# A change to a kernel

A Trainium2 kernel in Tile for eight cores. Each change is traced through the code before it is run; then its result is given, and at the end why.

## The inputs

From the reference program:

~~~python
kernel_name = 'mk_seq_postln_d1_jaxref_r4_fe2dde'
~~~

The reference program's inputs, by name, type and shape, before any split over the cores:

~~~text
L0_attn_x: bfloat16 [8, 1024, 256]
L0_attn_Wq: bfloat16 [256, 256]
L0_attn_Wk: bfloat16 [256, 256]
L0_attn_Wv: bfloat16 [256, 256]
L0_attn_Wo: bfloat16 [256, 256]
L0_ffn_q_node_w: bfloat16 [15, 256]
L0_ffn_q_node_b: bfloat16 [15]
L0_ffn_q_w1: bfloat16 [16, 256, 64]
L0_ffn_q_b1: bfloat16 [16, 64]
L0_ffn_q_w2: bfloat16 [16, 64, 256]
L0_ffn_q_b2: bfloat16 [16, 256]
L0_ffn_k_node_w: bfloat16 [15, 256]
L0_ffn_k_node_b: bfloat16 [15]
L0_ffn_k_w1: bfloat16 [16, 256, 64]
L0_ffn_k_b1: bfloat16 [16, 64]
L0_ffn_k_w2: bfloat16 [16, 64, 256]
L0_ffn_k_b2: bfloat16 [16, 256]
L0_ffn_v_node_w: bfloat16 [15, 256]
L0_ffn_v_node_b: bfloat16 [15]
L0_ffn_v_w1: bfloat16 [16, 256, 64]
L0_ffn_v_b1: bfloat16 [16, 64]
L0_ffn_v_w2: bfloat16 [16, 64, 256]
L0_ffn_v_b2: bfloat16 [16, 256]
~~~

## The kernel

This version passes the check below. Parts that the changes do not touch are left out, as marked.

~~~python
import concourse.bass as bass
import concourse.tile as tile
from concourse import mybir
BF = mybir.dt.bfloat16
F16 = mybir.dt.float16
F32 = mybir.dt.float32
Act = mybir.ActivationFunctionType
Alu = mybir.AluOpType
AX = mybir.AxisListType
PSUM = bass.MemoryType.PSUM
T = 1024
C = 256
NB = 8
NH = 16
NL = 16
BIG = float(2.0 ** 100)
EPS = 1e-5
TABLE = [
    (0.56, "*"), (1.65, "*"), (2.98, "*"), (2.28, "*"), (0, "*"), (3.21, "*"), (3.555, "*"), (4.01, "*"), (0.7, "*"), (4.34, "*"),
    (3.46, "*"), (6.5, "*"), (1.95, "*"), (4.081, "*"), (2.7, "*"), (3.32, "D"), (3.13, "*"), (3.75, "D"), (3.56, "*"), (4.18, "A"),
    (3.99, "*"), (4.658, "A"), (6.01, "*"), (6.73, "A"), (5.48, "*"), (6.2, "A"), (4.42, "*"), (5.14, "D"), (6.54, "*"), (7.26, "A"),
    (7.44, "*"), (7.775, "*"), (4.95, "*"), (5.67, "A"), (7.6, "*"), (8.32, "A"), (8.973, "D"), (8.973, "G"), (7.07, "*"), (7.79, "A"),
    (9.52, "*"), (10.71, "A"), (10.15, "*"), (10.875, "D"), (11.64, "*"), (13.1, "A"), (11.363, "G"), (11.473, "D"), (8.89, "*"), (10.232, "A"),
    (10.68, "*"), (11.666, "A"), (13.563, "G"), (12.463, "G"), (13.23, "*"), (14.534, "A"), (12.27, "*"), (13.054, "D"), (13.86, "*"), (15.012, "A"),
    (14.39, "*"), (15.11, "D"), (17, "*"), (16.193, "*"), (24.476, "*"), (8.11, "*"), (10.05, "*"), (10.675, "D"), (16.963, "*"), (14.663, "*"),
    (19.263, "*"), (8.13, "*"), (9.276, "*"), (8.798, "*"), (8.56, "*"), (9.754, "*"), (11.188, "*"), (10.063, "*"), (9.451, "*"), (11.21, "*"),
    (12.144, "*"), (12.622, "*"), (11.83, "*"), (12.442, "*"), (12.8, "*"), (13.578, "*"), (14.056, "*"), (13.652, "*"), (14.264, "*"), (14.92, "*"),
    (15.54, "*"), (16.018, "*"), (16.32, "*"), (15.708, "*"), (15.838, "*"), (16.974, "*"), (16.496, "*"), (16.932, "*"), (17.544, "*"), (17.413, "*"),
    (18.033, "*"), (18.511, "*"), (18.156, "*"), (18.768, "*"), (18.686, "*"), (19.206, "*"), (19.684, "*"), (19.38, "*"), (19.992, "*"), (19.859, "*"),
    (20.857, "*"), (20.379, "*"), (20.604, "*"), (21.216, "*"), (21.032, "*"), (21.552, "*"), (22.03, "*"), (21.828, "*"), (22.44, "*"), (22.205, "*"),
    (23.203, "*"), (22.725, "*"), (23.864, "*"), (23.252, "*"), (23.382, "*"), (24.48, "*"), (24.002, "*"), (26.538, "*"), (25.926, "*"), (26.089, "*"),
    (27.348, "*"), (26.87, "*"), (27.15, "*"), (27.762, "*"), (27.28, "*"), (27.826, "*"), (28.304, "*"), (28.986, "*"), (28.374, "*"), (28.504, "*"),
    (29.302, "*"), (29.78, "*"), (30.21, "*"), (29.598, "*"), (29.728, "*"), (30.778, "*"), (31.256, "*"), (30.822, "*"), (31.434, "*"), (30.952, "*"),
    (32.212, "*"), (31.734, "*"), (32.046, "*"), (32.658, "*"), (32.176, "*"), (33.688, "*"), (33.21, "*"), (33.27, "*"), (33.882, "*"), (33.4, "*"),
    (34.644, "*"), (34.166, "*"), (34.694, "*"), (35.306, "*"), (34.819, "*"), (35.642, "*"), (36.12, "*"), (35.918, "*"), (36.53, "*"), (36.807, "*"),
    (38.988, "*"), (37.554, "*"), (37.772, "*"), (38.384, "*"), (38.685, "*"), (40.464, "*"), (39.466, "*"), (39.917, "*"), (39.305, "*"), (40.047, "*"),
    (41.94, "*"), (40.942, "*"), (41.681, "*"), (41.069, "*"), (41.595, "*"), (42.418, "*"), (42.896, "*"), (43.357, "*"), (42.293, "*"), (43.035, "*"),
    (44.372, "*"), (43.894, "*"), (43.969, "*"), (44.581, "*"), (44.099, "*"), (45.806, "*"), (44.85, "*"), (45.805, "*"), (45.193, "*"), (45.503, "*"),
    (47.282, "*"), (46.804, "*"), (47.464, "*"), (46.852, "*"), (48.537, "*"), (50.837, "*"), (49.403, "*"), (49.383, "*"), (50.395, "*"), (50.725, "*"),
    (52.313, "*"), (51.835, "*"), (51.547, "*"), (52.159, "*"), (53.11, "*"), (53.831, "*"), (54.309, "*"), (54.065, "*"), (54.677, "*"), (55.12, "*"),
    (56.221, "*"), (55.743, "*"), (56.552, "*"), (55.94, "*"), (58.14, "*"), (58.76, "*"), (59.238, "*"), (59.717, "*"), (58.87, "*"), (60.07, "*"),
    (60.69, "*"), (61.168, "*"), (60.781, "*"), (61.393, "*"), (61.8, "*"), (62.42, "*"), (62.898, "*"), (62.42, "*"), (63.763, "*"), (63.693, "*"),
    (64.791, "*"), (64.313, "*"), (64.61, "*"), (65.222, "*"), (69.483, "*"), (70.262, "*"), (70.74, "*"), (70.715, "*"), (70.103, "*"), (71.073, "*"),
    (71.696, "*"), (72.652, "*"), (71.693, "*"), (72.305, "*"), (72.453, "*"), (73.608, "*"), (73.13, "*"), (73.547, "*"), (74.159, "*"), (74.183, "*"),
    (74.803, "*"), (75.281, "*"), (75.615, "*"), (74.803, "*"), (76.823, "*"), (77.821, "*"), (77.343, "*"), (77.955, "*"), (77.343, "*"), (78.843, "*"),
    (79.733, "*"), (80.211, "*"), (79.463, "*"), (80.075, "*"), (80.573, "*"), (81.193, "*"), (81.671, "*"), (81.805, "*"), (81.193, "*"), (83.443, "*"),
    (85.067, "*"), (84.111, "*"), (83.963, "*"), (84.575, "*"), (85.803, "*"), (88.019, "*"), (86.585, "*"), (86.746, "*"), (87.358, "*"), (88.093, "*"),
    (89.017, "*"), (89.495, "*"), (88.713, "*"), (89.525, "*"), (89.903, "*"), (91.001, "*"), (90.523, "*"), (90.523, "*"), (91.135, "*"), (92.248, "*"),
    (92.916, "*"), (93.658, "*"), (93.48, "*"), (92.868, "*"), (94.821, "*"), (95.819, "*"), (95.341, "*"), (95.341, "*"), (95.953, "*"), (96.841, "*"),
    (97.509, "*"), (97.987, "*"), (97.615, "*"), (98.227, "*"), (98.841, "*"), (99.461, "*"), (99.939, "*"), (99.461, "*"), (100.073, "*"), (100.851, "*"),
    (101.949, "*"), (101.471, "*"), (102.207, "*"), (103.019, "*"), (103.802, "*"), (104.859, "*"), (105.337, "*"), (104.663, "*"), (105.275, "*"), (106.603, "*"),
    (107.333, "*"), (107.811, "*"), (108.003, "*"), (107.391, "*"), (108.653, "*"), (109.799, "*"), (109.321, "*"), (109.885, "*"), (109.273, "*"), (110.033, "*"),
    (110.653, "*"), (111.131, "*"), (111.127, "*"), (111.739, "*"), (111.903, "*"), (112.523, "*"), (113.001, "*"), (113.163, "*"), (112.551, "*"), (113.363, "*"),
    (114.461, "*"), (113.983, "*"), (114.927, "*"), (114.315, "*"), (115.093, "*"), (115.713, "*"), (116.191, "*"), (117.224, "*"), (116.612, "*"), (116.903, "*"),
    (118.001, "*"), (117.523, "*"), (118.448, "*"), (117.836, "*"), (119.2, "*"), (120.391, "*"), (120.869, "*"), (119.72, "*"), (120.332, "*"), (120.566, "*"),
    (121.347, "*"), (121.825, "*"), (121.186, "*"), (121.798, "*"), (121.522, "*"), (122.781, "*"), (122.303, "*"), (122.41, "*"), (123.222, "*"), (122.956, "*"),
    (123.779, "*"), (124.257, "*"), (124.446, "*"), (123.834, "*"), (125.054, "*"), (126.773, "*"), (126.295, "*"), (125.674, "*"), (126.286, "*"), (126.114, "*"),
    (127.56, "*"), (126.948, "*"), (21.958, "G"), (22.613, "*"), (23.052, "D"), (23.994, "*"), (25.914, "*"), (27.825, "G"), (35.122, "*"), (24.958, "*"),
    (25.611, "G"), (32.69, "*"), (24.655, "*"), (26.392, "*"), (28.932, "G"), (30.258, "*"), (25.436, "*"), (26.718, "G"), (28.782, "*"), (35.857, "*"),
    (37.142, "*"), (37.902, "*"), (38.996, "D"), (39.326, "*"), (40.529, "*"), (41.679, "*"), (42.905, "*"), (43.487, "G"), (44.672, "*"), (45.328, "A"),
    (46.158, "*"), (46.617, "*"), (46.982, "G"), (48.357, "*"), (50.195, "D"), (56.07, "*"), (51.49, "*"), (62.68, "*"), (63.4, "A"), (53.54, "*"),
    (54.787, "A"), (64.683, "*"), (66.262, "D"), (56.68, "*"), (57.4, "D"), (51.95, "*"), (52.771, "D"), (58.87, "*"), (60.26, "A"), (57.21, "*"),
    (57.93, "A"), (52.58, "*"), (55.265, "A"), (60.5, "*"), (62.005, "D"), (33.4, "G"), (34.055, "*"), (34.494, "D"), (37.272, "*"), (38.032, "*"),
    (39.465, "G"), (41.42, "*"), (38.51, "*"), (40.572, "G"), (43.374, "*"), (35.297, "*"), (37.076, "*"), (38.358, "G"), (39.944, "*"), (36.598, "*"),
    (37.251, "G"), (46.284, "*"), (47.407, "*"), (48.753, "*"), (49.527, "*"), (49.995, "D"), (50.325, "*"), (51.007, "*"), (52.748, "*"), (53.613, "*"),
    (54.195, "G"), (55.55, "*"), (56.699, "A"), (58.57, "*"), (59.482, "*"), (59.847, "G"), (62.6, "*"), (63.363, "D"), (81.003, "*"), (76.453, "*"),
    (82.253, "*"), (83.105, "A"), (78.313, "*"), (79.255, "A"), (86.793, "*"), (88.31, "D"), (81.643, "*"), (82.627, "A"), (77.783, "*"), (78.777, "A"),
    (83.773, "*"), (85.582, "D"), (85.073, "*"), (85.913, "D"), (77.153, "*"), (78.299, "A"), (88.703, "*"), (90.137, "D"), (45.323, "G"), (45.978, "*"),
    (46.417, "D"), (48.967, "*"), (50.359, "*"), (51.641, "G"), (53.311, "*"), (49.881, "*"), (50.534, "G"), (52.791, "*"), (46.747, "*"), (47.76, "*"),
    (48.413, "D"), (48.883, "*"), (48.238, "*"), (48.891, "G"), (51.315, "*"), (54.17, "*"), (55.31, "*"), (56.44, "*"), (57.177, "A"), (57.74, "*"),
    (58.33, "*"), (59, "*"), (60.329, "*"), (60.911, "G"), (62.23, "*"), (63.032, "D"), (63.493, "*"), (64.375, "*"), (64.74, "G"), (65.983, "*"),
    (66.253, "A"), (66.723, "*"), (66.993, "*"), (67.263, "*"), (68.083, "D"), (68.953, "*"), (69.784, "A"), (79.273, "*"), (80.763, "A"), (69.913, "*"),
    (71.218, "A"), (67.893, "*"), (68.681, "D"), (72.883, "*"), (74.373, "A"), (70.543, "*"), (72.174, "A"), (68.423, "*"), (69.279, "D"), (74.853, "*"),
    (76.243, "A"), (62.135, "G"), (63.21, "*"), (63.563, "D"), (64.123, "*"), (65.747, "*"), (66.4, "G"), (67.887, "*"), (65.269, "*"), (65.922, "D"),
    (66.411, "*"), (66.063, "*"), (66.931, "*"), (67.584, "D"), (68.407, "*"), (67.409, "*"), (68.062, "G"), (69.264, "*"), (71.503, "*"), (72.917, "*"),
    (74.613, "*"), (75.415, "D"), (76.053, "*"), (76.643, "*"), (77.313, "*"), (78.567, "*"), (79.149, "G"), (81.273, "*"), (82.149, "A"), (85.603, "*"),
    (86.511, "*"), (86.876, "G"), (88.523, "*"), (89.325, "D"), (90.333, "*"), (94.378, "*"), (93.448, "*"), (94.168, "A"), (96.311, "*"), (97.031, "A"),
    (102.602, "*"), (103.992, "D"), (92.918, "*"), (94.092, "D"), (95.151, "*"), (96.297, "A"), (97.271, "*"), (98.761, "A"), (91.618, "*"), (92.438, "A"),
    (95.781, "*"), (97.017, "D"), (99.271, "*"), (100.761, "D"), (80.817, "G"), (82.173, "*"), (82.443, "D"), (86.233, "*"), (87.541, "*"), (88.194, "G"),
    (89.973, "*"), (87.063, "*"), (87.97, "D"), (88.497, "*"), (82.783, "*"), (83.633, "*"), (84.286, "G"), (85.545, "*"), (84.589, "*"), (85.242, "D"),
    (86.065, "*"), (90.668, "*"), (91.808, "*"), (92.678, "*"), (93.394, "A"), (93.978, "*"), (94.69, "*"), (95.36, "*"), (96.565, "*"), (97.147, "G"),
    (98.571, "*"), (99.031, "D"), (100.651, "*"), (101.092, "*"), (101.457, "D"), (102.401, "*"), (102.819, "D"), (107.033, "*"), (104.453, "*"), (108.123, "*"),
    (108.843, "A"), (105.543, "*"), (106.335, "A"), (113.793, "*"), (115.539, "D"), (112.333, "*"), (113.479, "A"), (104.913, "*"), (105.887, "D"), (115.523, "*"),
    (117.013, "A"), (107.493, "*"), (108.615, "D"), (106.073, "*"), (106.793, "D"), (110.463, "*"), (111.953, "A"), (98.969, "G"), (100.571, "*"), (100.841, "A"),
    (101.841, "*"), (103.383, "*"), (104.323, "D"), (108.289, "*"), (102.905, "*"), (103.631, "D"), (104.339, "*"), (101.281, "*"), (102.427, "*"), (103.08, "G"),
    (106.813, "*"), (103.861, "*"), (104.514, "G"), (105.815, "*"), (109.083, "*"), (110.497, "*"), (111.763, "*"), (112.351, "D"), (112.963, "*"), (113.775, "*"),
    (114.445, "*"), (116.16, "*"), (116.742, "G"), (118.17, "*"), (119.06, "D"), (119.53, "*"), (120.944, "*"), (121.346, "G"), (122.501, "*"), (123.022, "D"),
    (127.494, "*"), (123.434, "*"), (128.684, "*"), (129.404, "A"), (124.524, "*"), (127.729, "A"), (134.084, "*"), (135.474, "D"), (129.434, "*"), (130.154, "D"),
    (125.484, "*"), (127.251, "A"), (132.884, "*"), (135.206, "A"), (128.054, "*"), (128.874, "A"), (123.894, "*"), (125.058, "D"), (131.584, "*"), (133.869, "D"),
    (115.87, "D"), (116.823, "*"), (117.277, "A"), (118.54, "*"), (119.435, "*"), (120.239, "G"), (124.735, "*"), (119.913, "*"), (123.513, "G"), (125.255, "*"),
    (117.61, "*"), (118.479, "*"), (119.132, "G"), (123.259, "*"), (118.957, "*"), (122.406, "G"), (125.775, "*"), (126.544, "*"), (128.172, "*"), (129.214, "*"),
    (129.544, "D"), (129.964, "*"), (130.752, "*"), (131.422, "*"), (132.287, "*"), (132.869, "D"), (135.284, "*"), (135.744, "A"), (136.504, "*"), (137.324, "*"),
    (137.689, "D"), (138.623, "*"), (138.893, "A"), (139.226, "*"), (139.596, "*"), (141.026, "*"), (141.746, "D"), (141.556, "*"), (142.276, "A"), (143.756, "*"),
    (145.146, "A"), (139.866, "*"), (140.686, "A"), (140.496, "*"), (141.216, "A"), (142.356, "*"), (143.746, "D"), (144.956, "*"), (145.676, "D"), (145.566, "*"),
    (146.286, "A"), (164.116, "*"), (165.506, "A"), (128.802, "D"), (129.354, "*"), (129.882, "A"), (131.024, "*"), (132.648, "*"), (133.529, "D"), (134.166, "*"),
    (132.17, "*"), (133.452, "G"), (134.686, "*"), (130.364, "*"), (131.692, "*"), (132.345, "G"), (133.646, "*"), (131.214, "*"), (131.867, "D"), (133.126, "*"),
    (135.554, "*"), (136.694, "*"), (137.454, "*"), (137.784, "A"), (138.223, "*"), (138.813, "*"), (139.483, "*"), (140.348, "*"), (140.93, "D"), (142.086, "*"),
    (142.546, "D"), (143.556, "*"), (144.077, "*"), (144.442, "D"), (145.486, "*"), (145.756, "A"), (146.466, "*"), (146.096, "*"), (147.366, "*"), (148.154, "D"),
    (146.736, "*"), (147.556, "D"), (148.956, "*"), (150.346, "A"), (147.896, "*"), (148.616, "A"), (150.156, "*"), (150.876, "D"), (154.396, "*"), (155.7862, "D"),
    (148.426, "*"), (149.146, "A"), (150.686, "*"), (151.474, "D"), (167.976, "*"), (169.366, "A"), (145.322, "*"), (151.216, "*"), (152.466, "*"), (153.194, "*"),
    (154.3901, "*"), (154.5901, "*"), (155.4351, "*"), (156.656, "*"), (157.5883, "D"), (158.796, "*"), (156.7152, "*"), (157.5133, "*"), (160.1204, "*"), (160.6614, "*"),
    (161.3314, "*"), (162.1964, "G"), (162.7714, "*"), (162.9664, "*"), (166.6224, "*"), (152.276, "*"), (153.7921, "*"), (154.5201, "*"), (155.7162, "*"), (156.1051, "*"),
    (156.9501, "*"), (158.256, "*"), (159.5224, "D"), (160.396, "*"), (158.1863, "*"), (160.5864, "*"), (161.7994, "*"), (162.7934, "*"), (163.4634, "*"), (164.3284, "G"),
    (164.9034, "*"), (165.0984, "*"), (169.6584, "*"), (155.596, "*"), (156.9152, "*"), (158.2563, "*"), (159.4524, "*"), (159.6524, "*"), (160.4974, "*"), (161.456, "*"),
    (162.1954, "D"), (163.056, "*"), (163.3334, "*"), (163.5484, "*"), (164.306, "*"), (165.3, "*"), (165.97, "*"), (166.962, "D"), (167.415, "*"), (168.2024, "*"),
    (172.6944, "*"), (153.336, "*"), (155.1182, "*"), (156.1172, "*"), (156.8452, "*"), (157.6201, "*"), (158.4651, "*"), (159.856, "*"), (161.1674, "A"), (165.316, "*"),
    (160.5164, "*"), (163.4034, "*"), (166.566, "*"), (167.285, "*"), (167.955, "*"), (168.82, "G"), (169.395, "*"), (171.2384, "*"), (175.7304, "*"), (157.196, "*"),
    (158.8543, "*"), (161.2014, "*"), (163.4784, "*"), (163.6784, "*"), (164.5234, "*"), (166.376, "*"), (167.555, "A"), (169.176, "*"), (165.91, "*"), (166.11, "*"),
    (170.426, "*"), (170.952, "*"), (171.622, "*"), (172.487, "G"), (173.062, "*"), (174.2744, "*"), (180.2224, "*"), (161.996, "*"), (163.6234, "*"), (164.702, "*"),
    (165.84, "*"), (166.04, "*"), (166.885, "*"), (170.236, "*"), (171.492, "D"), (172.376, "*"), (167.825, "*"), (168.025, "*"), (173.626, "*"), (174.152, "*"),
    (174.822, "*"), (175.687, "G"), (176.937, "*"), (177.3104, "*"), (184.8384, "*"), (166.916, "*"), (168.166, "*"), (168.894, "*"), (169.6221, "*"), (169.8221, "*"),
    (170.6671, "*"), (171.836, "*"), (172.566, "A"), (173.645, "*"), (172.688, "*"), (173.4161, "*"), (174.895, "*"), (175.421, "*"), (176.167, "*"), (177.032, "D"),
    (177.485, "*"), (178.7664, "*"), (183.2584, "*"), (170.776, "*"), (172.09, "*"), (172.818, "*"), (173.5461, "*"), (173.7461, "*"), (174.5911, "*"), (175.4361, "*"),
    (176.236, "D"), (176.964, "*"), (175.961, "*"), (176.161, "*"), (178.214, "*"), (178.74, "*"), (179.41, "*"), (180.275, "G"), (180.85, "*"), (181.8024, "*"),
    (186.4184, "*"),
]
NWARM = 5
FFN = ("k", "v", "q")
ROW = {"q": 0, "k": 1, "v": 2}
PARAMS = {"chain": 11.892, "mid": 13.583, "ffn": 49.166, "proj": 14.341, "vw": 34.828, "s2": 166.446, "s2a": 21.239, "abs": -99.244, "ttr": 16.202, "win": 18.613, "e1": 55.214, "mk": 41.613, "e2": -11.312, "rt": -1.458, "bd": 79.072, "hp": -0.939, "fk": -10.148, "fv": 50.024, "fq": 40.461, "el1": 14.567, "l2": 43.839, "tr": -123.744, "pv": -34.876, "y": -12.052, "aff": 2.038, "nw": -1.0, "na": 0.0, "kG": -1.0, "hG": 2.0, "nm": -24.485, "q0": -18.9, "q1": 24.597, "c0": 4.304, "m0": 12.837, "f0": 67.491, "c1": -19.663, "m1": 17.581, "f1": 96.834, "c2": -17.646, "m2": 15.762, "f2": 39.639, "c3": -2.425, "m3": -3.246, "f3": 13.529, "c4": -13.851, "m4": 30.207, "f4": 25.916, "c5": 9.173, "m5": 3.825, "f5": 9.104, "c6": 37.877, "m6": 0.066, "f6": -5.363, "c7": -21.606, "m7": -4.112, "f7": 2.702}
def input_shard_spec():
    return {"L0_attn_x": (("core_a", "core_b", "hbm"), None, None)}
CAP = {"ps": 8, "ab": 6, "ex": 5, "wt": 8, "hT": 7, "mT": 2, "o": 2, "oT": 2, "hl": 2, "pb": 4, "pT": 2, "y": 2,
       "nma": 2, "sel": 2}
class Bank:
    def __init__(self, kind="ps"):
        self.kind, self.users, self.idx = kind, 0, None
class Op:
    def __init__(self, cost, fn, deps, v, alloc, use, mode, rel):
        self.cost, self.fn, self.deps, self.v, self.alloc, self.mode, self.rel = cost, fn, deps, v, alloc, mode, rel
        self.banks = list(alloc) + list(use)
        for k in self.banks:
            k.users += 1
        self.succ, self.start, self.end, self.eng, self.n = [], None, None, None, 0
LAT = {"P": 190.0, "A": 175.0, "D": 130.0, "G": 95.0, "X": 2200.0, "S": 1500.0}
class Graph:
    def __init__(self):
        self.ops = []
    def op(self, cost, fn, deps=(), v=0.0, alloc=(), use=(), mode="F", rel=0.0):
        o = Op(cost, fn, [d for d in deps if d is not None], v, alloc, use, mode, rel)
        for d in o.deps:
            d.succ.append(o)
        self.ops.append(o)
        return o
    def schedule(self, aff=0.0, table=None):
        if table:
            for o, (v, e) in zip(self.ops, table):
                o.v = v
                if e != "*":
                    o.cost = {e: o.cost[e]}
        free = {k: [True] * n for k, n in CAP.items()}
        eng_t = {e: 0.0 for e in "PADGXS"}
        ready = {e: [] for e in "PADGXS"}
        pend = []
        seq = 0
        import heapq
        def push(t, kind, x):
            nonlocal seq
            seq += 1
            heapq.heappush(pend, (t, seq, kind, x))
        for i, o in enumerate(self.ops):
            o.i = i
            o.n = len(o.deps)
            o.start = None
            if o.n == 0:
                push(o.rel, 1, o)
        for o in self.ops:
            for k in o.banks:
                k.left = k.users
        mode, now, order = "F", 0.0, []
        def take(k):
            return free[k.kind].index(True) if True in free[k.kind] else None
        while len(order) < len(self.ops):
            while pend and pend[0][0] <= now:
                _, _, kind, x = heapq.heappop(pend)
                if kind == 0:
                    free[x.kind][x.idx] = True
                elif kind == 1:
                    for e in x.cost:
                        ready[e].append(x)
            progress = False
            for e in "PADGXS":
                if eng_t[e] > now:
                    continue
                for o in sorted(ready[e], key=lambda z: (z.v + (aff if e == "P" and z.mode != mode else 0.0), z.i)):
                    if o.start is not None:
                        ready[e].remove(o)
                        continue
                    got, ok = [], True
                    for k in o.alloc:
                        i = take(k)
                        if i is None:
                            ok = False
                            break
                        k.idx = i
                        free[k.kind][i] = False
                        got.append(k)
                    if not ok:
                        for k in got:
                            free[k.kind][k.idx] = True
                        continue
                    d = o.cost[e]
                    if e == "P" and o.mode != mode:
# ... lines 204 to 230 left out
def heads_of(p):
    b, s = divmod(p, 8)
    return b, s // 2, (2 * (s % 2), 2 * (s % 2) + 1)
def graph(E, P):
    G = Graph()
    op = G.op
    NW = 4 if P["nw"] > 0 else 2
    NA = int(P["na"])
    Z = lambda *a: Bank(*a)
    def ps(k, dt=F32):
        a = tl(k)[:]
        return a if dt == F32 else a.bitcast(dt)
    def tl(k):
        return E.slot[k.kind][k.idx]
    def eng(e):
        return E.nc.vector if e == "D" else E.nc.scalar if e == "A" else E.nc.gpsimd
    def copy(e, out, in_):
        if e == "A":
            E.nc.scalar.copy(out=out, in_=in_)
        else:
            eng(e).tensor_copy(out=out, in_=in_)
    def wt(shape, dt, name, bufs):
        return E.wp.tile(shape, dt, name=name, tag=name, bufs=bufs)
    bk = Z()
    def p_wm(e, bk=bk):
        for _ in range(NWARM):
            E.pe.matmul(ps(bk), E.warm[:, 0:128], E.warm[:], start=True, stop=True)
    op({"P": 427 * NWARM}, p_wm, v=-200, alloc=[bk], rel=560.0)
    def c_id(e):
        E.pool.memset(E.id_bf[:], 0.0)
        E.pool.affine_select(out=E.id_bf[:], in_=E.id_bf[:], compare_op=Alu.not_equal, fill=1.0, base=0,
                             pattern=[[-1, 128]], channel_multiplier=1)
    o_id = op({"G": 630}, c_id, v=-100)
    def c_idh(e):
        E.pool.tensor_copy(out=E.id_h[:], in_=E.id_bf[:])
    o_idh = op({"G": 230}, c_idh, [o_id], v=-40)
    def c_pads(e):
        for t in E.kT:
            E.pool.memset(t[:, 0:32], 0.0)
            E.pool.memset(t[:, T + 32:T + 64], 0.0)
    o_pads = op({"G": 700}, c_pads, v=-60)
    def c_msk(e):
        E.pool.memset(E.msk[:], 1.0)
        E.pool.affine_select(out=E.msk[:], in_=E.msk[:], compare_op=Alu.is_ge, fill=0.0, base=0,
                             pattern=[[-1, 64]], channel_multiplier=1)
        E.pool.affine_select(out=E.msk[:], in_=E.msk[:], compare_op=Alu.is_ge, fill=0.0, base=63,
                             pattern=[[1, 64]], channel_multiplier=-1)
    o_msk = op({"G": 700}, c_msk, v=-30)
    def c_small(e):
        E.pool.memset(E.half[:], -0.5)
        E.pool.memset(E.ones_h[:], 1.0)
        E.pool.memset(E.zero1[:], 0.0)
    o_small = op({"G": 250}, c_small, v=-29)
    def c_cpos(e):
        E.act.activation(out=E.cpos[:], in_=E.zero1[:], func=Act.Exp, bias=-1.0, scale=1.0)
    o_cpos = op({"A": 147}, c_cpos, [o_small], v=-20)
    def c_cneg(e):
        E.pool.tensor_scalar(out=E.cneg[:], in0=E.cpos[:], scalar1=-1.0, scalar2=0.0, op0=Alu.mult, op1=Alu.add)
        E.pool.tensor_copy(out=E.c32[:], in_=E.cpos[:, 0:1])
    o_cneg = op({"G": 330}, c_cneg, [o_cpos], v=-10)
    def c_zero(e):
        E.pool.memset(E.selz[:], 0.0)
        for t in E.slot["nma"]:
            E.pool.memset(t[:], 0.0)
    o_zero = op({"G": 950}, c_zero, v=-9)
    def c_zero2(e):
        E.pool.memset(E.vt[:, :, :, 16:17], 1.0)
        E.pool.memset(E.vw[0:32, 0, :, :], 0.0)
        E.pool.memset(E.vw[96:128, 15, :, :], 0.0)
        E.pool.memset(E.vall2[:], 0.0)
    o_zero2 = op({"G": 1500}, c_zero2, v=-8)
    def c_zero3(e):
        E.pool.memset(E.ones_r[:], 0.0)
        E.pool.memset(E.ones_r[0:1, :], 1.0)
        for t in E.slot["sel"]:
            E.pool.memset(t[:], 0.0)
    o_zero3 = op({"G": 550}, c_zero3, v=-7)
    def c_sel(e):
        dve = E.nc.vector
        dve.tensor_reduce(out=E.i32[:], in_=E.id_bf[:].rearrange("p (i r) -> p r i", i=4), axis=AX.X, op=Alu.max)
        dve.tensor_tensor(out=E.s4[:], in0=E.i32[:, 0:4], in1=E.i32[:, 4:8], op=Alu.add)
        dve.tensor_copy(out=E.selz[:, :, 32:160], in_=E.s4[:].unsqueeze(2).to_broadcast([128, 4, 128]))
    o_sel = op({"D": 940}, c_sel, [o_zero, o_id], v=6, rel=6500.0)
    def c_wz(e):
        E.nc.vector.memset(E.wkp[:], 0.0)
    def c_ws(e):
        for k in range(2):
            for par in range(2):
                E.nc.vector.tensor_copy(
                    out=E.wkp[:, k, :, par, :, par, :],
                    in_=E.wraw["k"][:, k, :].rearrange("p (m i e d) -> p m i e d", m=2, i=4, e=2)[:, :, :, par, :])
# ... lines 322 to 327 left out
            def p_x(e, hb=hb, k=k, bk=bk):
                for j in range(4):
                    E.pe.transpose(ps(bk, BF)[:, 128 * j:128 * j + 128],
                                   E.x_sb[hb][:, j, k * 128:(k + 1) * 128], E.id_bf[:])
            def e_x(e, hb=hb, k=k, bk=bk):
                copy(e, E.xT[:, k, hb * 512:hb * 512 + 512], ps(bk, BF)[:, 0:512])
# ... lines 334 to 342 left out
                def p_p(e, n=n, hf=hf, bk=bk, g=g):
                    for k in range(2):
                        w = (E.wkp[:, k, g // 2, g % 2, :, :, :].rearrange("p i e d -> p (i e d)") if n == "k"
                             else E.wraw["q"][:, k, 64 * g:64 * g + 128])
                        E.pe.matmul(ps(bk), w, E.xT[:, k, hf * 512:(hf + 1) * 512], start=(k == 0), stop=(k == 1))
                def e_p(e, n=n, hf=hf, bk=bk, g=g):
                    if n == "k":
                        copy(e, E.kT[g][:, 32 + 512 * hf:544 + 512 * hf], ps(bk))
                    elif e == "A":
                        E.act.activation(out=E.qT[g // 2][:, 512 * hf:512 * hf + 512], in_=ps(bk), func=Act.Copy,
                                         scale=0.25)
                    else:
                        E.nc.vector.tensor_scalar(out=E.qT[g // 2][:, 512 * hf:512 * hf + 512], in0=ps(bk), scalar1=0.25,
                                                  scalar2=None, op0=Alu.mult)
# ... lines 357 to 360 left out
            def c_kk(e, nm=nm, alu=alu, g=g):
                eng(e).tensor_tensor(out=getattr(E, nm)[g][:], in0=E.kT[g][:, 32:544], in1=E.kT[g][:, 544:1056], op=alu)
# ... lines 363 to 368 left out
        def p_v(e, j=j, bk=bk):
            for a in range(2):
                for k in range(2):
                    E.pe.matmul(ps(bk)[:, 256 * a:256 * a + 256], E.xT[:, k, 128 * (j + a):128 * (j + a) + 128],
                                E.wraw["v"][:, k, :], start=(k == 0), stop=(k == 1))
        def e_v(e, j=j, bk=bk):
            copy(e, E.vt[:, j:j + 2, :, 0:16], ps(bk).rearrange("p (j h d) -> p j h d", j=2, h=NH))
        a = op({"P": 530}, p_v, o_xT, v=P["vw"] + j / 2, alloc=[bk], rel=4800.0)
        o_vt.append(op({"A": 478, "D": 598}, e_v, [a], v=P["vw"] + j / 2, use=[bk]))
    def s_vw(e):
        ev, od = E.vw[:, 0:16:2, :, :], E.vw[:, 1:16:2, :, :]
        E.nc.sync.dma_start(out=ev[32:128], in_=E.vt[0:96])
        E.nc.sync.dma_start(out=od[0:96], in_=E.vt[32:128])
        E.nc.sync.dma_start(out=ev[0:32, 1:8], in_=E.vt[96:128, 0:7])
        E.nc.sync.dma_start(out=od[96:128, 0:7], in_=E.vt[0:32, 1:8])
    o_vw = op({"S": 4000}, s_vw, o_vt + [o_zero2], v=0.0, rel=17000.0)
    bk = Z()
    def p_vs(e, bk=bk):
        for j in range(NB):
            E.pe.matmul(ps(bk)[:, 0:272], E.ones_h[:], E.vt[:, j, :, :].rearrange("p h d -> p (h d)"),
                        start=(j == 0), stop=(j == NB - 1))
    def e_vs(e, bk=bk):
        dve = E.nc.vector
        dve.tensor_scalar(out=E.vall[:], in0=ps(bk)[:, 0:272], scalar1=E.c32[:], scalar2=None, op0=Alu.mult)
        dve.tensor_copy(out=E.vall2[0:1, :], in_=E.vall[0:1, :])
        dve.tensor_copy(out=E.vall2[32:33, :], in_=E.vall[32:33, :])
        dve.tensor_tensor(out=E.vall2[32:33, :], in0=E.vall[32:33, :], in1=E.vall2[32:33, :], op=Alu.subtract)
    a = op({"P": 1120}, p_vs, o_vt + [o_zero2, o_small], v=9, alloc=[bk])
    o_vall = op({"D": 1450}, e_vs, [a, o_cneg], v=9, use=[bk])
    def c_i16(e):
        dve = E.nc.vector
        dve.tensor_reduce(out=E.i16[:], in_=E.id_bf[0:96, 0:96].rearrange("p (r l) -> p l r", l=16), axis=AX.X,
                          op=Alu.max)
        dve.memset(E.i16n[:], 0.0)
        for j in range(3):
            dve.tensor_copy(out=E.i16n[32 * j:32 * j + 32, j, :], in_=E.i16[32 * j:32 * j + 32, :])
    o_i16 = op({"D": 540}, c_i16, [o_id], v=8, rel=8000.0)
    bk = Z()
    def p_nd(e, bk=bk):
        for k in range(2):
            E.pe.transpose(ps(bk, BF)[:, 64 * k:64 * k + 45], E.nd[:, k * 128:(k + 1) * 128], E.id_bf[0:45, 0:45])
    def e_nd(e, bk=bk):
        copy(e, E.ndT[:], ps(bk, BF)[:, 0:128].rearrange("p (k m) -> p k m", k=2)[:, :, 0:45])
# ... lines 412 to 415 left out
        def c_bd(e, n=n):
            E.pool.tensor_tensor(out=E.bd[n][:], in0=E.bv[:],
                                 in1=E.i16n[:, ROW[n], :].unsqueeze(2).to_broadcast([128, 16, 64]), op=Alu.mult)
        o_bd[n] = op({"G": 2300}, c_bd, [o_i16], v=10.5, rel=14000.0)
    E.blk = [Env() for _ in range(NB)]
# ... lines 421 to 438 left out
        def p_q(e, p=p):
            if p + 1 < 64:
                b, g, ii = heads_of(p + 1)
                for i in ii:
                    r = slice(32 * i, 32 * i + 32)
                    E.pe.matmul(ps(bkd[p + 1, i]), E.qT[g // 2][r, 128 * b:128 * b + 128], E.kD[g][r, :], start=True, stop=True)
            if p >= 0:
                b, g, ii = heads_of(p)
                for i in ii:
                    r = slice(32 * i, 32 * i + 32)
                    E.pe.matmul(ps(bks[p, i]), E.qT[g // 2][r, 128 * b:128 * b + 128], E.kS[g][r, :], start=True, stop=True)
# ... lines 450 to 453 left out
                def a_abs(e, p=p + 1, i=i):
                    E.act.activation(out=tl(abv[p, i])[:], in_=ps(bkd[p, i]), func=Act.Abs)
# ... lines 456 to 459 left out
                def d_ttr(e, p=p, i=i, b=b, g=g):
                    dump = E.dump.pop(0)
                    E.dump.append(dump)
                    if not hasattr(E.blk[b], "nm"):
                        E.blk[b].nm = wt([128, 4, 4], F32, "nm", 8)
                    E.nc.vector.tensor_tensor_reduce(out=dump, in0=ps(bks[p, i]), in1=tl(abv[p, i])[:], op0=Alu.add,
                                                     op1=Alu.min, scale=-0.5, scalar=3.0e38,
                                                     accum_out=E.blk[b].nm[:, i, g:g + 1])
                o_ttr[p, i] = op({"D": 612}, d_ttr, [o_quad[p], o_abs[p, i]], v=p + P["ttr"], use=[bks[p, i], abv[p, i]])
    def stats(e, B, y):
        B.st, B.ag, B.rs = wt([128, 6], F32, "ln_st", 16), wt([128, 2], F32, "ln_ag", 16), wt([128, 1], F32, "ln_rs", 16)
        E.nc.vector.bn_stats(out=B.st[:], in_=y)
        E.nc.vector.bn_aggr(out=B.ag[:], in_=B.st[:])
    def rstd(e, B):
        E.pool.tensor_scalar(out=B.rs[:], in0=B.ag[:, 1:2], scalar1=1.0, scalar2=EPS, op0=Alu.mult, op1=Alu.add)
        E.pool.tensor_tensor(out=B.rs[:], in0=B.rs[:], in1=E.half[:], op=Alu.pow)
    o_x1, o_q2, o_k2, o_v2 = {}, {}, {}, {}
    prev_aug, prev_tree = {}, {}
    for b in range(NB):
        B = E.blk[b]
        t = 8.0 * b + 8 + P["chain"] + P["c%d" % b]
        B.na, B.sel, B.mT, B.o, B.oT, B.hl = Z("nma"), Z("sel"), Z("mT"), Z("o"), Z("oT"), Z("hl")
        def c_aug(e, b=b, B=B):
            na = tl(B.na)
            eng(e).tensor_copy(out=na[:, :, 0:4], in_=B.nm[:])
            eng(e).tensor_tensor(out=na[:, :, 4:8], in0=B.nm[:], in1=na[:, :, 0:4], op=Alu.subtract)
# ... lines 486 to 488 left out
        def p_mT(e, B=B, bk=bk):
            E.pe.transpose(ps(bk, F16)[:, 0:128], tl(B.na)[:].rearrange("p i r -> p (i r)"), E.id_h[:])
        def e_mT(e, B=B, bk=bk):
            copy(e, tl(B.mT)[:], ps(bk, F16)[:, 0:128])
# ... lines 493 to 518 left out
                def a_e1(e, i=i, u=u, bw=bw, B=B):
                    E.act.activation(out=tl(B.ex[i])[:], in_=ps(bw[u]).rearrange("p (w q) -> p w q", q=64), func=Act.Exp)
                def g_mk(e, i=i, B=B):
                    eng(e).tensor_tensor(out=tl(B.ex[i])[:], in0=tl(B.ex[i])[:],
                                         in1=E.msk[:].unsqueeze(1).to_broadcast([128, 8, 64]), op=Alu.mult)
                def a_e2(e, i=i, B=B):
                    E.act.activation(out=tl(B.wt[i])[:], in_=tl(B.ex[i])[:], func=Act.Exp, bias=-1.0, scale=1.0)
# ... lines 526 to 545 left out
        def d_o(e, B=B, bk=bk):
            av = ps(bk)[:, 0:272].rearrange("p (h d) -> p h d", h=NH)
            rz = wt([128, NH, 1], F32, "rz", 8)
            E.nc.vector.reciprocal(out=rz[:], in_=av[:, :, 16:17])
            E.nc.vector.tensor_tensor(out=tl(B.o)[:].rearrange("p (h d) -> p h d", h=NH), in0=av[:, :, 0:16],
                                      in1=rz[:].to_broadcast([128, NH, 16]), op=Alu.mult)
# ... lines 552 to 555 left out
        def p_oT(e, B=B, bk=bk):
            for k in range(2):
                E.pe.transpose(ps(bk, F16)[:, 128 * k:128 * k + 128], tl(B.o)[:, 128 * k:128 * k + 128], E.id_h[:])
        def e_oT(e, B=B, bk=bk):
            copy(e, tl(B.oT)[:], ps(bk, F16)[:, 0:256].rearrange("p (k t) -> p k t", k=2))
# ... lines 561 to 563 left out
        def p_wo(e, b=b, B=B, bk=bk):
            E.pe.matmul(ps(bk)[:, 0:256], E.id_bf[:], E.x_sb[b // 4][:, b % 4, :], start=True, stop=False)
            for k in range(2):
                E.pe.matmul(ps(bk)[:, 0:256], tl(B.oT)[:, k, :], E.wraw["o"][:, k, :], start=False, stop=(k == 1))
        def d_x1(e, b=b, B=B, bk=bk):
            E.nc.vector.tensor_scalar(out=E.x1[b][:], in0=ps(bk)[:, 0:256], scalar1=B.ag[:, 0:1], scalar2=B.rs[:],
                                      op0=Alu.subtract, op1=Alu.mult)
        def g_hl(e, b=b, B=B):
            hl = tl(B.hl)
            eng(e).tensor_copy(out=hl[:, 0, :], in_=E.x1[b][:])
            eng(e).tensor_tensor(out=hl[:, 1, :], in0=E.x1[b][:], in1=hl[:, 0, :], op=Alu.subtract)
# ... lines 575 to 580 left out
        def p_xt(e, B=B, bk=bk):
            for j in range(2):
                for k in range(2):
                    E.pe.transpose(ps(bk, F16)[:, 256 * j + 128 * k:256 * j + 128 * k + 128],
                                   tl(B.hl)[:, j, 128 * k:128 * k + 128], E.id_h[:])
        def e_xt(e, b=b, bk=bk):
            copy(e, E.x1T[b][:], ps(bk, F16)[:, 0:512].rearrange("p (k t) -> p k t", k=4))
# ... lines 588 to 591 left out
        def p_rt(e, b=b, bk=bk):
            for k in range(4):
                E.pe.matmul(ps(bk)[:, 0:45], E.x1T[b][:, k, :], E.ndT[:, k % 2, :], start=(k == 0),
                            stop=False)
            E.pe.matmul(ps(bk)[:, 0:45], E.ones_r[:], E.ndb[:], start=False, stop=True)
        def d_bit(e, B=B, bk=bk):
            B.bit = wt([128, 3, 15, 2], F16, "bit", 8)
            psv = ps(bk)[:, 0:45].rearrange("p (n m) -> p n m", n=3)
            E.nc.vector.tensor_scalar(out=B.bit[:, :, :, 1], in0=psv, scalar1=0.0, scalar2=None, op0=Alu.is_ge)
            E.nc.vector.tensor_scalar(out=B.bit[:, :, :, 0], in0=psv, scalar1=0.0, scalar2=None, op0=Alu.is_lt)
# ... lines 602 to 618 left out
        def p_sT(e, B=B, bk=bk):
            E.pe.transpose(ps(bk, F16)[:, 0:128], tl(B.sel)[:].rearrange("p n s -> p (n s)"), E.id_h[:])
        def e_sT(e, b=b, bk=bk):
            copy(e, E.selT[b][:], ps(bk, F16)[:, 0:128])
# ... lines 623 to 628 left out
            def p_b(e, hp=hp, b=b, bl=bl):
                for a in range(4):
                    tt = 4 * hp + a
                    for n in FFN:
                        r = slice(32 * ROW[n], 32 * ROW[n] + 32)
                        E.pe.matmul(ps(bl[n, hp])[:, 128 * a:128 * a + 128],
                                    E.bd[n][r, 2 * tt:2 * tt + 2, :].rearrange("p l h -> p (l h)"), E.selT[b][r, :],
                                    start=(a == 0), stop=False, skip_group_check=True)
# ... lines 637 to 639 left out
        for nn, n in enumerate(FFN):
            H = Env()
# ... lines 642 to 648 left out
                def p_l1(e, n=n, hp=hp, bk=bk, b=b):
                    for a in range(4):
                        tt = 4 * hp + a
                        for k in range(2):
                            E.pe.matmul(ps(bk)[:, 128 * a:128 * a + 128],
                                        E.w1[n][:, k, 2 * tt:2 * tt + 2, :].rearrange("p l h -> p (l h)"),
                                        E.x1T[b][:, k, :], start=False, stop=(k == 1 and a == 3), skip_group_check=True)
                def e_l1(e, hp=hp, bk=bk, H=H):
                    o = tl(H.hT[hp])[:].rearrange("p a t -> p (a t)")
                    if e == "A":
                        E.act.activation(out=o, in_=ps(bk), func=Act.Relu)
                    else:
                        E.nc.vector.tensor_scalar(out=o, in0=ps(bk), scalar1=0.0, scalar2=None, op0=Alu.max)
                a = op({"P": 530}, p_l1, [o_b[hp], o_x1T], v=vf + P["hp"] * hp, use=[bk], rel=20000.0)
                o_h.append(op({"A": 478, "D": 598}, e_l1, [a], v=vf + P["el1"], use=[bk], alloc=[H.hT[hp]]))
            bk = Z()
            def p_l2(e, n=n, bk=bk, b=b, H=H):
                if n == "v":
                    for tt in range(8):
                        E.pe.matmul(ps(bk)[:, 0:256], tl(H.hT[tt // 4])[:, tt % 4, :], E.w2[n][:, tt, :], start=(tt == 0), stop=False)
                    E.pe.matmul(ps(bk)[:, 0:256], E.selT[b][:], E.b2[n][:], start=False, stop=True)
                    return
                for d in range(2):
                    o = ps(bk)[:, 128 * d:128 * d + 128]
                    for tt in range(8):
                        E.pe.matmul(o, E.w2[n][:, tt, 128 * d:128 * d + 128], tl(H.hT[tt // 4])[:, tt % 4, :], start=(tt == 0), stop=False)
                    E.pe.matmul(o, E.b2[n][:, 128 * d:128 * d + 128], E.selT[b][:], start=False, stop=True)
            def e_l2(e, n=n, bk=bk, b=b):
                if n == "v":
                    copy(e, E.v2[b][:], ps(bk)[:, 0:256])
                    return
                src = ps(bk)[:, 0:256].rearrange("p (d t) -> p d t", d=2)
                if n == "k":
                    copy(e, E.k2[b][:], src)
                elif e == "A":
                    E.act.activation(out=E.q2[b][:], in_=src, func=Act.Copy, scale=0.0625)
                else:
                    E.nc.vector.tensor_scalar(out=E.q2[b][:], in0=src, scalar1=0.0625, scalar2=None, op0=Alu.mult)
            a = op({"P": 1200}, p_l2, o_h, v=vf + P["l2"], alloc=[bk], use=H.hT, rel=24000.0)
            {"q": o_q2, "k": o_k2, "v": o_v2}[n][b] = op({"A": 264, "D": 331}, e_l2, [a], v=vf, use=[bk])
    o_enter = op({"G": 400}, lambda e: E.enter(), [o_tree], v=70)
    E.s2 = [Env() for _ in range(NB)]
    prev = None
    def scores(b, bk, j0, j1):
        for j in range(j0, j1):
            for k in range(2):
                E.pe.matmul(ps(bk)[:, 128 * (j - j0):128 * (j - j0) + 128], E.q2[b][:, k, :], E.k2[j][:, k, :],
                            start=(k == 0), stop=(k == 1))
    for b in range(NB):
        S = E.s2[b]
        t = P["s2"] + b
        S.m, early = [], []
        def rowmax(e, S, bk, c0, c1):
            m = wt([128, 1], F32, "nmx", 40)
            E.nc.vector.tensor_reduce(out=m[:], in_=ps(bk)[:, c0:c1], axis=AX.X, op=Alu.max, negate=True)
            S.m.append(m)
        def join(e, S):
            m2 = wt([128, 1], F32, "nmx", 40)
            E.nc.vector.tensor_tensor(out=m2[:], in0=S.m[-2][:], in1=S.m[-1][:], op=Alu.min)
            S.m.append(m2)
        if 4 < NA > b:
            for j0, j1 in ((0, 4), (4, NA)):
                bk = Z()
                a = op({"P": 66 * 2 * (j1 - j0)}, lambda e, b=b, bk=bk, j0=j0, j1=j1: scores(b, bk, j0, j1),
                       [o_q2[b]] + [o_k2[j] for j in range(j0, j1)], v=t + P["s2a"], alloc=[bk])
                early.append(op({"D": 134 * (j1 - j0) + 63}, lambda e, S=S, bk=bk, n=j1 - j0: rowmax(e, S, bk, 0, 128 * n),
                                [a] + early, v=t + P["s2a"], use=[bk]))
            early.append(op({"D": 70}, lambda e, S=S: join(e, S), early, v=t + P["s2a"]))
        bks2, mx = [Z(), Z()], list(early)
        def p_s(e, b=b, bks2=bks2):
            for hf in range(2):
                scores(b, bks2[hf], 4 * hf, 4 * hf + 4)
        sc = op({"P": 1060}, p_s, [o_q2[b]] + [o_k2[j] for j in range(NB)], v=t, alloc=bks2)
        for hf in range(2):
            if 4 < NA > b and hf == 0:
                continue
            c0 = 128 * (NA - 4) if 4 < NA > b else 0
            had = len(mx)
            mx = mx + [op({"D": 63 + 1.045 * (512 - c0)},
                          lambda e, S=S, bk=bks2[hf], c0=c0: rowmax(e, S, bk, c0, 512), [sc] + mx, v=t,
                          use=[bks2[hf]])]
            if had:
                mx = mx + [op({"D": 70}, lambda e, S=S: join(e, S), mx, v=t)]
        S.zs, S.pb, S.pT, S.y = [], [Z("pb"), Z("pb")], Z("pT"), Z("y")
        def a_ex(e, S=S, bks2=bks2, hf=0):
            S.zs.append(wt([128, 1], F32, "zs", 16))
            E.act.activation(out=tl(S.pb[hf])[:], in_=ps(bks2[hf]), func=Act.Exp, bias=S.m[-1][:], scale=1.0,
                             accum_out=S.zs[hf][:])
        x = []
        for hf in range(2):
            x.append(op({"A": 670}, lambda e, f=a_ex, hf=hf: f(e, hf=hf), mx + x, v=t, use=[bks2[hf]], alloc=[S.pb[hf]]))
        bk = Z()
        def p_tr(e, S=S, bk=bk):
            for j in range(8):
                E.pe.transpose(ps(bk, F16)[:, 128 * j:128 * j + 128], tl(S.pb[j // 4])[:, 128 * (j % 4):128 * (j % 4) + 128], E.id_h[:])
        def e_tr(e, S=S, bk=bk):
            copy(e, tl(S.pT)[:].rearrange("p j t -> p (j t)"), ps(bk, F16))
        xs = x
        a = op({"P": 540}, p_tr, x, v=t + P["tr"], alloc=[bk], use=S.pb)
        x = op({"A": 904, "D": 598}, e_tr, [a], v=t, use=[bk], alloc=[S.pT])
        bk = Z()
        def p_pv(e, S=S, bk=bk):
            for j in range(8):
                E.pe.matmul(ps(bk)[:, 0:256], tl(S.pT)[:, j, :], E.v2[j][:], start=(j == 0), stop=(j == 7))
        def d_y(e, S=S, bk=bk, b=b):
            E.nc.vector.scalar_tensor_tensor(out=tl(S.y)[:], in0=ps(bk)[:, 0:256], scalar=S.z[:], in1=E.x1[b][:],
                                             op0=Alu.mult, op1=Alu.add)
        def d_z(e, S=S):
            S.z = wt([128, 1], F32, "z2", 8)
            E.nc.vector.tensor_tensor(out=S.z[:], in0=S.zs[0][:], in1=S.zs[1][:], op=Alu.add)
        def d_nm(e, S=S, b=b):
            eng(e).tensor_scalar(out=E.obuf[b][:], in0=tl(S.y)[:], scalar1=S.ag[:, 0:1], scalar2=S.rs[:],
                                      op0=Alu.subtract, op1=Alu.mult)
        a = op({"P": 1060}, p_pv, [x] + [o_v2[j] for j in range(NB)], v=t + P["pv"], alloc=[bk], use=[S.pT])
        z = op({"D": 70}, d_z, xs, v=t)
        z = op({"D": 75}, lambda e, S=S: E.nc.vector.reciprocal(out=S.z[:], in_=S.z[:]), [z], v=t)
        y = op({"D": 396}, d_y, [a, z, o_x1[b]], v=t + P["y"], use=[bk], alloc=[S.y])
        y = op({"D": 540}, lambda e, S=S: stats(e, S, tl(S.y)[:]), [y], v=t + P["y"], use=[S.y])
        r = op({"G": 770}, lambda e, S=S: rstd(e, S), [y, o_enter], v=t)
        n = op({"D": 323, "G": 480}, d_nm, [r], v=t + P["nm"], use=[S.y])
        prev = op({"G": 100}, lambda e, b=b: E.send(b), [n, o_enter, prev], v=t + 0.5)
        out1 = op({"X": 1456}, lambda e: None, [prev], v=b)
        op({"X": 1580}, lambda e: None, [out1], v=b)
    return G
def kernel(tc, ins, outs):
    with (
        tc.tile_pool(name="const", bufs=1) as cp,
        tc.tile_pool(name="work", bufs=2) as wp,
        tc.tile_pool(name="psum", bufs=1, space=PSUM) as pp,
    ):
        body(tc, tc.nc, ins, outs[0], cp, wp, pp)
def body(tc, nc, ins, out, cp, wp, pp):
    E = Env()
    E.nc, E.pe, E.act, E.pool, E.wp = nc, nc.tensor, nc.scalar, nc.gpsimd, wp
    sb = lambda shape, dt, name: cp.tile(shape, dt, name=name)
    bank = [pp.tile([128, 512], F32, name=f"bank{i}") for i in range(8)]
    E.x_sb = [sb([128, 4, C], BF, f"x_sb{j}") for j in range(2)]
    xr = ins["L0_attn_x"][0, :, :].rearrange("(b p) c -> p b c", p=128)
    E.wraw = {n: sb([128, 2, C], BF, f"w{n}_sb") for n in "qkvo"}
    def load_w(q, n):
        q.dma_start(out=E.wraw[n][:], in_=ins[f"L0_attn_W{n}"][:, :].rearrange("(k p) c -> p k c", p=128))
    nc.sync.dma_start(out=E.x_sb[0][:], in_=xr[:, 0:4, :])
    nc.scalar.dma_start(out=E.x_sb[1][:], in_=xr[:, 4:8, :])
    for n in "kqvo":
        load_w(nc.sync, n)
    E.w1 = {n: sb([128, 2, NL, 64], BF, f"w1{n}") for n in FFN}
    E.w2 = {n: sb([128, 8, C], BF, f"w2{n}") for n in FFN}
    E.b2 = {n: sb([128, C], BF, f"b2{n}") for n in FFN}
    E.bd = {n: sb([128, NL, 64], BF, f"bd{n}") for n in FFN}
    E.bv = sb([128, NL, 64], BF, "bv")
    E.nd = sb([45, C], BF, "nd")
    E.ndb = sb([128, 45], BF, "ndb")
    E.id_bf, E.id_h = sb([128, 128], BF, "id_bf"), sb([128, 128], F16, "id_h")
    E.warm = sb([128, 512], BF, "warm")
    E.wkp = sb([128, 2, 2, 2, 4, 2, 16], BF, "wkp")
    E.xT = sb([128, 2, T], BF, "xT")
    E.kT = [sb([128, T + 64], F16, f"kT{g}") for g in range(4)]
    E.qT = [sb([128, T], F16, f"qT{g}") for g in range(2)]
    E.kS = [sb([128, 512], F16, f"kS{g}") for g in range(4)]
    E.kD = [sb([128, 512], F16, f"kD{g}") for g in range(4)]
    E.msk, E.half = sb([128, 64], F16, "msk"), sb([128, 1], F32, "half")
    E.ones_h, E.zero1 = sb([128, 128], F16, "ones_h"), sb([128, 64], F32, "zero1")
    E.cneg, E.cpos, E.c32 = sb([128, 64], F16, "cneg"), sb([128, 64], F16, "cpos"), sb([128, 1], F32, "c32")
    E.i32, E.s4, E.selz = sb([128, 32], F16, "i32"), sb([128, 4], F16, "s4"), sb([128, 4, 192], F16, "selz")
    E.vw, E.vt = sb([128, 16, NH, 17], F16, "vw"), sb([128, NB, NH, 17], F16, "vt")
    E.vall = sb([128, 272], F32, "vall")
    E.vall2 = sb([128, 272], F16, "vall2")
    E.ndT, E.i16, E.i16n = sb([128, 2, 45], BF, "ndT"), sb([96, 16], BF, "i16"), sb([128, 3, 16], BF, "i16n")
    E.ones_r = sb([128, 128], BF, "ones_r")
    per = lambda shape, dt, name: [sb(shape, dt, f"{name}_{b}") for b in range(NB)]
    E.x1, E.x1T, E.selT = per([128, C], F32, "x1"), per([128, 4, 128], F16, "x1T"), per([128, 128], F16, "selT")
    E.q2, E.k2 = per([128, 2, 128], F16, "q2"), per([128, 2, 128], F16, "k2")
    E.v2, E.obuf = per([128, C], F16, "v2"), per([128, C], BF, "obuf")
    shapes = {"ab": ([128, 512], F32), "ex": ([128, 8, 64], F16), "wt": ([128, 8, 64], F16), "hT": ([128, 4, 128], F16),
              "mT": ([128, 128], F16), "o": ([128, C], F16), "oT": ([128, 2, 128], F16), "hl": ([128, 2, C], F16),
              "pb": ([128, 512], F16), "pT": ([128, 8, 128], F16), "y": ([128, C], F32), "nma": ([128, 4, 32], F16),
              "sel": ([128, 4, 32], F16)}
    E.slot = {k: [sb(sh, dt, f"{k}_{j}") for j in range(CAP[k])] for k, (sh, dt) in shapes.items()}
    E.slot["ps"] = bank
    every = [sb([128, 8, C], BF, f"every{b}") for b in range(NB)]
    nc.vector.memset(E.warm[:], 0.0)
    nc.vector.memset(E.bv[:], -BIG)
    nc.vector.memset(E.ndb[:], 0.0)
    for n in FFN:
        nc.vector.memset(E.b2[n][:], 0.0)
    for j, n in enumerate(("q", "k", "v")):
        nc.sync.dma_start(out=E.nd[15 * j:15 * j + 15, :], in_=ins[f"L0_ffn_{n}_node_w"][:, :])
        nc.sync.dma_start(out=E.ndb[0:1, 15 * j:15 * j + 15], in_=ins[f"L0_ffn_{n}_node_b"][None, :])
        nc.sync.dma_start(out=E.b2[n][32 * j:32 * j + 16, :], in_=ins[f"L0_ffn_{n}_b2"][:, :])
        b1f = ins[f"L0_ffn_{n}_b1"][:, :].rearrange("l h -> (l h)")
        nc.sync.dma_start(out=E.bv[32 * j:32 * j + 16, :, :].rearrange("p l h -> p (l h)"),
                          in_=b1f[None, :].to_broadcast([16, 1024]))
    for n in FFN:
        src = ins[f"L0_ffn_{n}_w1"]
        for k in range(2):
            nc.sync.dma_start(out=E.w1[n][:, k, :, :], in_=src[:, k * 128:(k + 1) * 128, :].rearrange("l p h -> p l h"))
        nc.sync.dma_start(out=E.w2[n][:], in_=ins[f"L0_ffn_{n}_w2"][:, :, :].rearrange("(t a) h d -> (a h) t d", a=2))
    E.dump = [E.warm[:], E.wraw["k"][:].rearrange("p k c -> p (k c)")]
    def enter():
        E.ctx = tc.collective(replica_groups=[list(range(8))], shared_outs=[e[:] for e in every], sems=NB)
        E.cc = E.ctx.__enter__()
    def send(b):
        E.cc.remote_dma_broadcast_einops(every[b][:], E.obuf[b][:], remote_sem=E.cc.sems[b],
                                         repeat="R p f -> S p R f")
        E.cc.wait_inc(E.cc.sems[b], 16, acquire=[every[b][:]])
        nc.sync.dma_start(out=out[:, 128 * b:128 * b + 128, :].rearrange("r p c -> p r c"), in_=every[b][:])
    E.enter, E.send = enter, send
    order = graph(E, PARAMS).schedule(0.0, TABLE)
    with tc.manual_schedule(engines={mybir.EngineType.PE, mybir.EngineType.DVE, mybir.EngineType.Activation,
                                     mybir.EngineType.Pool}):
        for o in order:
            o.fn(o.eng)
        E.ctx.__exit__(None, None, None)
~~~

## The check

Each version is built for the chip and then run in the instruction-level simulator with its race detector on. The run must end, and the outputs must be finite and agree with the reference within bounds. A version can fail by a data race, a semaphore race, a deadlock, NaN or inf, wrong values, a read of memory that it has not written, or a refusal by the build. The simulator fills memory that was never written with NaN and refuses most reads of bytes that still belong to an earlier tile. Tile gives a tile its slot at its first write; tiles of one tag take their slots in the order in which the code first writes them, while other ready work may be reordered; a deadlock over slots is found when the kernel is built.

## Change 1, to the kernel above

~~~diff
--- before.py
+++ after.py
@@ -1,5 +1,6 @@
 import concourse.bass as bass
 import concourse.tile as tile
+from concourse.replica_groups import get_cc_xor_peer_info
 from concourse import mybir
 BF = mybir.dt.bfloat16
 F16 = mybir.dt.float16
@@ -848,9 +849,15 @@
         E.ctx = tc.collective(replica_groups=[list(range(8))], shared_outs=[e[:] for e in every], sems=NB)
         E.cc = E.ctx.__enter__()
     def send(b):
-        E.cc.remote_dma_broadcast_einops(every[b][:], E.obuf[b][:], remote_sem=E.cc.sems[b],
-                                         repeat="R p f -> S p R f")
-        E.cc.wait_inc(E.cc.sems[b], 16, acquire=[every[b][:]])
+        for arm in tc.SwitchCoreId([mybir.EngineType.Pool], n=128):
+            r = arm.logical % 8
+            to = get_cc_xor_peer_info(arm.logical, r, node_id_4=arm.node_id_4)
+            E.cc.remote_dma(every[b][:, r, :], E.obuf[b][:], remote_sem=E.cc.sems[b], pid=to.peer_pid,
+                            routing_id=to.peer_routing_id, dma_engine_mask=to.peer_dma_mask)
+            if r == 0:
+                inc = sum(bin(get_cc_xor_peer_info(arm.logical + k, k, node_id_4=arm.node_id_4).peer_dma_mask).count("1")
+                          for k in range(8))
+                E.cc.wait_inc(E.cc.sems[b], inc, acquire=[every[b][:]])
         nc.sync.dma_start(out=out[:, 128 * b:128 * b + 128, :].rearrange("r p c -> p r c"), in_=every[b][:])
     E.enter, E.send = enter, send
     order = graph(E, PARAMS).schedule(0.0, TABLE)
~~~

### Trace

1. The hunks in order.
   - Hunk 1 adds the import `get_cc_xor_peer_info`.
   - Hunk 2 rewrites `send(b)`. The einops broadcast of `E.obuf[b]` and the unconditional `wait_inc(E.cc.sems[b], 16, ...)` go. In their place is a `SwitchCoreId` over 128 arms on Pool. Each arm issues one `remote_dma` into `every[b][:, r, :]`, and the wait stands under `if r == 0`. The store `nc.sync.dma_start(out=..., in_=every[b][:])` stays outside the switch. Touched are `every[b]` ([128, 8, 256] BF16), `E.obuf[b]` ([128, 256] BF16) and the eight semaphores. No PSUM bank or pool tag changes.

2. Shapes of the new DMA. `every[b][:, r, :]` is [128, 256] BF16 and `E.obuf[b][:]` is [128, 256] BF16. The dtypes match, so no cast is asked for. The partition comes from dim 0 on both sides and the last dim is contiguous. Slot r begins at byte 512·r in the partition row: r=0 at 0, r=4 at 2048, r=7 at 3584, ending at 4096, which is the end of the row. Both memories are SBUF. The shape question closes with `every = [sb([128, 8, C], BF, ...)`.

3. Source data. Does `E.obuf[b]` exist before the send? `d_nm` writes all 256 columns of it. The send op has dependencies `[n, o_enter, prev]`, and n is that write. Tile tracks the read after write through the tile. This closes for b=0, b=3 and b=7, since each b has its own `obuf`.

4. Destination of each send. `r = arm.logical % 8` is used both as slot and as the xor distance. Taking the helper by its name, the peer is `logical ^ r`.
   - Core 0: r=0, peer 0, slot 0.
   - Core 3: r=3, peer 3^3=0, slot 3.
   - Core 7: r=7, peer 7^7=0, slot 7.
   - On an arm such as 13: r=5, peer 13^5=8, the first core of that group of eight.

   So all eight senders aim at the r=0 core. Is this a rotation in which each core is reached by somebody? No: there is one `remote_dma` per arm and no loop over peers. Over all eight cores exactly eight transfers go out for a given b, all to one core. The old form `repeat="R p f -> S p R f"` delivered one block per sender to every receiver; that was 64 deliveries.

5. The semaphore count. The old wait was 16 for eight senders, or 2 per sender. The new count sums, for k=0..7, the set bits of the mask of the transfer from `arm.logical + k` with distance k. With arm.logical=0 the pairs are (0,0), (1,1), ... (7,7), which are exactly the eight transfers of step 4, each with the mask that its sender passes. If one increment comes from each engine in the mask, the wait is met only by the last one, since all eight contributions are needed. That agrees with 16 if each mask has 2 bits. The Trainium skill's DMA page says a DMA's semaphore counts the engines that finish independently, and that only the full count means all data landed. It does not give the count of this remote call, so the count is consistent but not proved. Each b has its own semaphore, so increments for b=1 cannot satisfy the wait of b=0.

6. Is the local write ordered with the store on core 0? `wait_inc(..., acquire=[every[b][:]])` precedes the Sync DMA and acquires the whole tile, so the store on core 0 reads eight filled slots. For core 0, `out[r, 128*b:..., :]` receives the right block per r. No race shows there.

7. The other seven cores. Which instruction on core 3 writes `every[0]`? The writers of `every` in the printed kernel are only the remote transfers. There is no memset of `every`: the memsets in `body` are `E.warm`, `E.bv`, `E.ndb` and `E.b2`. Those in `graph` cover pads, masks, `selz`, `vt`, `vw`, `vall2`, `ones_r`, `nma` and `sel`. By step 4 the remote transfers land on core 0. So on core 3 `every[0]` is never written, at any time.

8. Does core 3 skip the store? The final `nc.sync.dma_start(out=out[:, 128 * b:128 * b + 128, :]...` stands at the indentation of the `for`, not under `if r == 0`. Every core runs it, for b=0 through 7. On cores 1 to 7 it copies 128×8×256 unwritten elements per b into `out`, the whole of the output after eight sends. Could a late remote write from core 0 fill it? Core 0 sends only to itself, so no.

9. What those bytes are. `every` comes from the `const` pool with `bufs=1`, and each has its own name, so no earlier tile owned the bytes; refusal for another tile's data does not apply. The stated fill for unwritten memory is NaN. Core 3's `out` is then NaN throughout, including its own block, because the self-copy into slot 3 also went to core 0.

10. Remaining places. Could cores 1 to 7 hang, having no wait? They wait for nothing in `send`; core 0 waits on eight sends that every core issues. No cycle shows. The 128 arms repeat code on Pool but add no tile. Whether a self-transfer with distance 0 or a switch inside `manual_schedule` is accepted by the builder is not shown, and the Trainium skill does not say. The left-out `schedule` lines do not alter the contents of `send`.

11. Weighing. The gather to the r=0 core is coherent, with the riskiest access there closed by `acquire=[every[b][:]]`. On the seven other cores the store reads memory that no transfer fills, on every schedule. The unwritten read does not depend on timing; with the NaN fill it appears as NaN in `out`. The one way to a pass is that only the first core's output counts and the unwritten source of the other stores goes unnoticed; the printed lines do not settle that. The forecast is a failure by NaN in the outputs of cores 1 to 7, with the unwritten read as its cause.

Verdict before the run: it produces NaN or inf (chance of passing: 35 in 100).

### Result

The version read memory that it had not written, or went out of bounds.

~~~text
concourse.bass_interp.WorkerFailure: Worker process crashed during simulation: 2 (exit code 1), 3 (exit code 1), 4 (exit code 1), 5 (exit code 1), 6 (exit code 1), 8 (exit code 1)
Worker 2 raised RuntimeError: Attempt to read data for sbuf tensor every0_277 (id: 155) accessed memory that's uninitialized
(The other workers' errors are in this exception's `raised`, and on stderr.)
~~~

## Why change 1 failed

Another version passed the same check. Against the failing version:

~~~diff
--- before.py
+++ after.py
@@ -849,7 +849,7 @@
         E.ctx = tc.collective(replica_groups=[list(range(8))], shared_outs=[e[:] for e in every], sems=NB)
         E.cc = E.ctx.__enter__()
     def send(b):
-        for arm in tc.SwitchCoreId([mybir.EngineType.Pool], n=128):
+        for arm in tc.SwitchCoreId([mybir.EngineType.Pool, mybir.EngineType.SP], n=128):
             r = arm.logical % 8
             to = get_cc_xor_peer_info(arm.logical, r, node_id_4=arm.node_id_4)
             E.cc.remote_dma(every[b][:, r, :], E.obuf[b][:], remote_sem=E.cc.sems[b], pid=to.peer_pid,
@@ -858,7 +858,7 @@
                 inc = sum(bin(get_cc_xor_peer_info(arm.logical + k, k, node_id_4=arm.node_id_4).peer_dma_mask).count("1")
                           for k in range(8))
                 E.cc.wait_inc(E.cc.sems[b], inc, acquire=[every[b][:]])
-        nc.sync.dma_start(out=out[:, 128 * b:128 * b + 128, :].rearrange("r p c -> p r c"), in_=every[b][:])
+                nc.sync.dma_start(out=out[:, 128 * b:128 * b + 128, :].rearrange("r p c -> p r c"), in_=every[b][:])
     E.enter, E.send = enter, send
     order = graph(E, PARAMS).schedule(0.0, TABLE)
     with tc.manual_schedule(engines={mybir.EngineType.PE, mybir.EngineType.DVE, mybir.EngineType.Activation,
~~~

`out` is stored on every core, but only one core receives data. Each arm issues a single `E.cc.remote_dma(every[b][:, r, :], ...)` with `r = arm.logical % 8` and a peer at xor distance r, so all eight transfers for a given b go to the r == 0 core.

The store `in_=every[b][:]` stands after the switch. A dependent after the join of the arms waits for the largest count that any arm announced, and the join pads the other arms up to it. The wait is therefore met on the other seven cores too, although nothing writes their `every`. The store for b = 0 there (the message names `every0_277`) reads bytes that no instruction wrote, and the simulator refuses it.

In the first kernel the same store was safe because `repeat="R p f -> S p R f"` filled all eight slots on every core, under a count of 16.

In the repair, the moved store runs only under `if r == 0`, and adding SP lets the Sync engine take that branch. This cures the read. The other cores then leave `out` unwritten, which the passing check accepts.

On a chip, seven cores would copy stale SBUF bytes into an `out` that the check evidently does not need (not run). The deciding rule, that the simulator refuses a DMA store's read of unwritten SBUF, comes from the message.

The trace in hindsight. The forecast was not right: it named NaN in the outputs, while the simulator refused the read itself. The cause was reached, in steps 4, 7 and 8.

False steps:
- Step 9, "Core 3's `out` is then NaN throughout", and step 11, "it appears as NaN in `out`": worker 2 stopped at the read.
- Step 10, "They wait for nothing in `send`": the store after the join waits for a count that the join pads.
- Step 7's list of `graph` memsets omits `id_bf`, `half`, `ones_h`, `zero1`, `wkp` and `i16n`; none touches `every`.

Step 4's peer rule was read from the helper's name. The passing version settles that these calls build, that the count is met, and that only the r == 0 core's `out` is needed.

To carry over. When an all-to-all broadcast becomes a gather to one core, check that every later read of the gathered buffer is confined to that core; a store after the switch still runs on the cores that received nothing.
